# A change to a kernel

A Trainium2 kernel in raw Bass. Each change is traced through the code before it is run; then its result is given, and at the end why.

## The inputs

From the reference program:

~~~python
kernel_name = 'mk_recurrent_d1_jaxref_r4_1a1044'
_drawn_inputs = setup_inputs
def setup_inputs(seed: int=0):
    np.random.seed(seed)
    _w = jnp.asarray
    def _L0_attn_setup():
        import jax, jax.numpy as jnp
        import numpy as np
        BASE_THETA = 0.5
        K_DOP = 0.2
        K_NOR = 0.15
        K_SERO = 0.1
        DIM = 256
        key = jax.random.key(seed)
        ks = jax.random.split(key, 9)
        scale = 1.0 / np.sqrt(DIM)
        x = jax.random.normal(ks[0], (2, 512, DIM), dtype=jnp.float32)
        Wq = jax.random.normal(ks[1], (DIM, DIM), dtype=jnp.float32) * scale
        bq = jnp.zeros((DIM,), dtype=jnp.float32)
        Wk = jax.random.normal(ks[2], (DIM, DIM), dtype=jnp.float32) * scale
        bk = jnp.zeros((DIM,), dtype=jnp.float32)
        Wv = jax.random.normal(ks[3], (DIM, DIM), dtype=jnp.float32) * scale
        bv = jnp.zeros((DIM,), dtype=jnp.float32)
        Wo = jax.random.normal(ks[4], (DIM, DIM), dtype=jnp.float32) * scale
        bo = jnp.zeros((DIM,), dtype=jnp.float32)
        return {'x': x, 'Wq': Wq, 'bq': bq, 'Wk': Wk, 'bk': bk, 'Wv': Wv, 'bv': bv, 'Wo': Wo, 'bo': bo}
    _L0_attn_in = _L0_attn_setup()
    def _L0_ffn_setup():
        import jax, jax.numpy as jnp
        import numpy as np
        B, S, D, E, H = (4, 512, 256, 8, 1024)
        key = jax.random.key(seed)
        ks = jax.random.split(key, 7)
        scale_d = 1.0 / np.sqrt(D)
        scale_h = 1.0 / np.sqrt(H)
        return {'x': jax.random.normal(ks[0], (B, S, D), dtype=jnp.float32), 'Wr': jax.random.uniform(ks[1], (D, E), jnp.float32, -scale_d, scale_d), 'br': jnp.zeros((E,), jnp.float32), 'W1': jax.random.uniform(ks[2], (E, D, H), jnp.float32, -scale_d, scale_d), 'b1': jax.random.uniform(ks[3], (E, H), jnp.float32, -scale_d, scale_d), 'W2': jax.random.uniform(ks[4], (E, H, D), jnp.float32, -scale_h, scale_h), 'b2': jax.random.uniform(ks[5], (E, D), jnp.float32, -scale_h, scale_h)}
    _L0_ffn_in = _L0_ffn_setup()
    _d = {'L0_attn_x': _L0_attn_in['x'], 'L0_attn_Wq': _L0_attn_in['Wq'], 'L0_attn_bq': _L0_attn_in['bq'], 'L0_attn_Wk': _L0_attn_in['Wk'], 'L0_attn_bk': _L0_attn_in['bk'], 'L0_attn_Wv': _L0_attn_in['Wv'], 'L0_attn_bv': _L0_attn_in['bv'], 'L0_attn_Wo': _L0_attn_in['Wo'], 'L0_attn_bo': _L0_attn_in['bo'], 'L0_ffn_Wr': _L0_ffn_in['Wr'], 'L0_ffn_br': _L0_ffn_in['br'], 'L0_ffn_W1': _L0_ffn_in['W1'], 'L0_ffn_b1': _L0_ffn_in['b1'], 'L0_ffn_W2': _L0_ffn_in['W2'], 'L0_ffn_b2': _L0_ffn_in['b2']}
    _x0 = _d['L0_attn_x']
    _d['L0_attn_x'] = jax.random.normal(jax.random.fold_in(jax.random.key(seed), 1), (4, 1024, 256), dtype=_x0.dtype)
    del _x0
    return _d
def setup_inputs(seed=0):
    import zlib
    import numpy as np
    out = dict(_drawn_inputs(seed))
    spreads = {'L0_attn_bq': (0.0, 0.8),
     'L0_attn_bk': (0.0, 0.8),
     'L0_attn_bv': (0.0, 0.8),
     'L0_attn_bo': (0.0, 0.8),
     'L0_ffn_br': (0.0, 0.612)}
    factors = {'L0_attn_Wq': 4.104,
     'L0_attn_Wk': 3.927,
     'L0_attn_Wv': 3.808,
     'L0_attn_Wo': 3.193,
     'L0_ffn_Wr': 3.069,
     'L0_ffn_W1': 3.018,
     'L0_ffn_b1': 8.0,
     'L0_ffn_W2': 2.841,
     'L0_ffn_b2': 8.0}
    for name, (base, spread) in spreads.items():
        noise = np.random.default_rng([zlib.crc32(name.encode()), seed]).standard_normal(out[name].shape)
        drawn = base * np.exp(spread * noise) if base else spread * noise
        out[name] = jnp.asarray(drawn.astype(out[name].dtype))
    for name, factor in factors.items():
        out[name] = (out[name] * factor).astype(out[name].dtype)
    return out
~~~

## The kernel

This version passes the check below. Parts that the changes do not touch are left out, as marked.

~~~python
from contextlib import ExitStack
import concourse.bass as bass
from concourse import mybir
P = 128
F32 = mybir.dt.float32
F32R = mybir.dt.float32r
I32 = mybir.dt.int32
ALU = mybir.AluOpType
ACT = mybir.ActivationFunctionType
X = mybir.AxisListType.X
LN_EPS = 1e-5
BASE_THETA, K_SIGMOID, K_TANH, K_RELU = 0.5, 0.2, 0.15, 0.1
def block_attention_moe(nc, x, Wq, bq, Wk, bk, Wv, bv, Wo, bo, Wr, br, W1, b1, W2, b2, out):
    B, S, D = x.shape
    E, _, H = W1.shape
    DC = D // P
    HC = H // P
    TPB = S // P
    NT = B * TPB
    MAX_TILES = NT + E - 1
    HALF = S // 2
    AHEAD = 2
    TABLE = MAX_TILES + AHEAD
    SM = E + 2
# ... lines 25 to 31 left out
    with ExitStack() as ctx:
        def sb(name, shape, dt=F32):
            return ctx.enter_context(nc.sbuf_tensor(name, shape, dt))
        def sem(name):
            return ctx.enter_context(nc.semaphore(name))
        ps = ctx.enter_context(nc.psum_tensor("ps", [P, 8, 512], F32))
        ident = sb("ident", [P, P])
        before = sb("before", [P, P])
# ... lines 40 to 43 left out
        bias_cols = sb("bias_cols", [P, 3 * DC])
        BQ, BK, BV = 0, DC, 2 * DC
# ... lines 46 to 48 left out
        kappa = sb("kappa", [P, 1])
        r_col = sb("r_col", [P, DC])
        attn_const = sb("attn_const", [P, D])
        M_hi, M_lo = sb("M_hi", [P, DC, D], F32R), sb("M_lo", [P, DC, D], F32R)
        G_hi, G_lo = sb("G_hi", [P, DC, D], F32R), sb("G_lo", [P, DC, D], F32R)
        R_parts = sb("R_parts", [P, DC, 2, SM], F32R)
        small_w = sb("small_w", [P, DC, SM])
        xn_all = sb("xn_all", [P, NT, D])
        xn_cur = sb("xn_cur", [P, TPB, D])
        xnT_hi, xnT_lo = sb("xnT_hi", [P, DC, S], F32R), sb("xnT_lo", [P, DC, S], F32R)
# ... lines 59 to 70 left out
        x_in = [sem(f"x_in{b}") for b in range(B)]
# ... lines 72 to 74 left out
        const_pe, const_act, const_dve = sem("const_pe"), sem("const_act"), sem("const_dve")
# ... lines 76 to 78 left out
        xn_ready, xn_kept = sem("xn_ready"), sem("xn_kept")
        lnT_done, lnT_hi, lnT_lo = sem("lnT_done"), sem("lnT_hi"), sem("lnT_lo")
# ... lines 81 to 94 left out
        y_done, y_biased, y_tanh, g_ready, g_stored = (sem("y_done"), sem("y_biased"),
                                                       sem("y_tanh"), sem("g_ready"),
                                                       sem("g_stored"))
        cur_in = sem("cur_in")
        prep_done, prep_hi, prep_ready = sem("prep_done"), sem("prep_hi"), sem("prep_ready")
# ... lines 100 to 105 left out
        slot_ready = sem("slot_ready")
        g_in = [sem("g_in0"), sem("g_in1")]
# ... lines 108 to 117 stand in the diff
        logits = sb("logits", [P, 2, E, TPB])
        best = sb("best", [P, TPB])
# ... lines 120 to 131 left out
        after = sb("after", [P, E, TABLE])
# ... lines 133 to 135 left out
        with ExitStack() as experts:
            def ex(name, shape, dt=F32):
                return experts.enter_context(nc.sbuf_tensor(name, shape, dt))
# ... lines 139 to 144 left out
            b1_all = [ex(f"b1_all{i}", [P, H]) for i in range(2)]
            rowT_h, rowT_l = ex("rowT_h", [P, DC, P], F32R), ex("rowT_l", [P, DC, P], F32R)
# ... lines 147 to 153 stand in the diff
        relu_s = sb("relu_s", [P, S])
        neg_max = sb("neg_max", [P, 2, 2])
# ... lines 156 to 165 left out
        S_BANK, PT_BANK, O_BANK = 0, 4, 6
        HID_BANK, HT_BANK, ROW_BANK, Y_BANK = 0, 2, 4, 5
        JT, JU, JV = 4, 4, TPB // 2
        JOBS = JT + JU + JV
        JV0, JV1 = range(JT + JU, JT + JU + JV // 2), range(JT + JU + JV // 2, JOBS)
        def prep_ps(q):
            if q < JT + JU:
                return ps[:, S_BANK + q % 4, :]
            return ps[:, PT_BANK + q - (JT + JU), :]
        KA = K_SIGMOID / 2
        KT, KR = K_TANH / KA, K_RELU / KA
        def wait_apart(engine, semaphore, value):
            engine.wait_ge(semaphore, value)
            engine.sem_inc(passed, 1)
# ... lines 180 to 186 left out
        def _(sp):
            for first, src in ((BQ, bq), (BK, bk), (BV, bv)):
                sp.dma_start(bias_rows[first:first + DC, :], src.rearrange("(c p) -> c p", p=P)).then_inc(small_in, 16)
            for dst, src in ((wo_raw, Wo), (wk_raw, Wk), (wq_raw, Wq), (wv_raw, Wv)):
                sp.dma_start(dst[:, :, 0:D], chunked(src)).then_inc(qkvo_in, 16)
            for b in range(B):
                sp.dma_start(xn_all[:, b * TPB:(b + 1) * TPB, :],
                             x_rows[b * S:(b + 1) * S, :].rearrange("(i p) d -> p i d", p=P)
                             ).then_inc(x_in[b], 16)
            sp.dma_start(b2_all[:, :], b2.rearrange("e (a d) -> a (e d)", a=1).to_broadcast([P, E * D])
                         ).then_inc(b2_in, 16)
# ... lines 198 to 203 stand in the diff
            sp.wait_ge(scattered, 16 * NT)
            def load_row(t):
                start = sp.value_load(tile_row[0:1, bass.ds(t, 1)], min_val=0, max_val=E * REGION - P)
                sp.dma_start(row[:, :], sorted_x[bass.ds(start, P), :]).then_inc(row_in, 16)
            load_row(0)
            sp.dma_start(sorted_g[NT * P:, :].rearrange("(i p) d -> p i d", p=P),
                         zeros[:, :].rearrange("p (a d) -> p a d", a=1)
                         .to_broadcast([P, MAX_TILES - NT, D])).then_inc(tail_filled, 16)
            sp.wait_ge(rowT_done, 1)
# ... lines 213 to 221 stand in the diff
            sp.wait_ge(rowT_done, 2)
            load_row(AHEAD)
            total = sp.value_load(first_tile[0:1, E:E + 1], min_val=E, max_val=MAX_TILES)
            with sp.Fori(1, total) as t:
                wait_apart(sp, rowT_done, t + AHEAD)
                load_row(t + AHEAD)
                store_g(t - 1)
            store_g(total - 1)
            for j in range(2):
                sp.dma_start(x_tile[:, j, :], x_rows[j * P:(j + 1) * P, :]).then_inc(xt_in[j], 16)
            def batch(b, last):
                if not last:
                    sp.wait_ge(prep_done, b * JOBS + JT)
                    sp.dma_start(xn_cur[:, :, :], xn_all[:, bass.ds(b * TPB + TPB, TPB), :]
                                 ).then_inc(cur_in, 16)
                for j in range(TPB):
                    sp.wait_ge(out_ready, b * TPB + j + 1)
# ... lines 239 to 246 left out
            for j in range(2):
                sp.wait_ge(out_sent[j], 16 * NT // 2)
        @block.gpsimd
        def _(pool):
            nc.gpsimd.memset(zeros[:, :], 0.0).then_inc(zeros_ready, 1)
            nc.gpsimd.memset(ident[:, :], 0.0).then_inc(pool_step, 1)
# ... lines 253 to 292 left out
            for b in range(B):
                pool.wait_ge(slots_ready, b + 1)
                pool.wait_ge(xn_kept, b + 1)
                for i in range(b * TPB, (b + 1) * TPB):
                    pool.indirect_dma_start(sorted_x, bass.IndirectOffsetOnAxis(ap=slot_i[:, i:i + 1], axis=0),
                                            xn_all[:, i, :], None).then_inc(scattered, 16)
# ... lines 299 to 307 left out
            total = pool.value_load(first_tile[0:1, E:E + 1], min_val=E, max_val=MAX_TILES)
            wait_apart(pool, g_stored, total * 16 + 16)
# ... lines 310 to 319 left out
            def batch(b, last):
                for j in range(TPB):
# ... lines 322 to 329 left out
                    nc.gpsimd.tensor_tensor(g_tile[:, par, :], g_tile[:, par, :], x_tile[:, par, :],
                                            ALU.add).then_inc(out_ready, 1)
# ... lines 332 to 338 left out
        def _(act):
            act.dma_start(bo_row[:, :], bo.rearrange("(a d) -> a d", a=1)).then_inc(router_in, 16)
            act.dma_start(br_all[:, :], br.rearrange("(a e) -> a e", a=1).to_broadcast([P, E])).then_inc(router_in, 16)
            act.dma_start(small_w[:, :, 0:E], chunked(Wr)).then_inc(router_in, 16)
# ... lines 343 to 346 left out
                nc.scalar.activation(std[:, :], std[:, :], ACT.Sqrt).then_inc(std_ready, 1)
# ... lines 348 to 360 stand in the diff
                nc.scalar.activation(xn_all[:, bass.ds(b * TPB, TPB), :], xn_cur[:, :, :], ACT.Copy
                                     ).then_inc(xn_kept, 1)
            def high_w1(e, par):
                act.wait_ge(w1_in, e * 16 + 16)
                nc.scalar.activation(w1_hi[par][:, :, :], w1_raw[:, :, :], ACT.Copy).then_inc(w1_high, 1)
# ... lines 366 to 371 stand in the diff
            with act.Fori(1, B - 1) as b:
                ln_batch(b, True)
            ln_batch(B - 1, False)
            def row_high(t):
                act.wait_ge(rowT_done, t + 1)
                nc.scalar.activation(rowT_h[:, :, :], ps[:, ROW_BANK, 0:D].rearrange("p (c n) -> p c n", c=DC),
                                     ACT.Copy).then_inc(rowT_hi, 1)
            def gelus(t):
                for h in range(2):
# ... lines 381 to 389 stand in the diff
            gelus(0)
            row_high(1)
            def tile(t, weights=()):
                act.wait_ge(hidT_done, t * 2 + 2)
                nc.scalar.activation(hidT_h[:, HC // 2:, :], ps[:, HT_BANK + 1, :].rearrange(
                    "p (c n) -> p c n", n=P), ACT.Copy).then_inc(hidT_hi1, 1)
# ... lines 396 to 401 left out
                act.wait_ge(y_biased, t + 1)
# ... lines 403 to 417 left out
            t0, t1 = bounds(E - 1)
# ... lines 419 to 438 stand in the diff
                nc.scalar.activation(theta[:, j % 2, cols], bank, ACT.Tanh, bias=c_cur[:, 1, j:j + 1], scale=0.5)
                nc.scalar.activation(tanh_s[:, cols], bank, ACT.Tanh, bias=c_cur[:, 0, j:j + 1]
                                     ).then_inc(tanhs_done, 1)
            def relu(j, h):
                nc.scalar.activation(relu_s[:, h * HALF:(h + 1) * HALF], ps[:, S_BANK + 2 * (j % 2) + h, :], ACT.Relu,
                                     bias=c_cur[:, 0, j:j + 1], scale=KR).then_inc(acts_done, 1)
# ... lines 445 to 455 left out
            def transposed_high(n, j):
                act.wait_ge(pT_done, n * 2 + 2)
                nc.scalar.activation(pT_hi[j % 2][:, TPB // 2:, :], ps[:, PT_BANK + 1, :].rearrange(
                    "p (c n) -> p c n", n=P), ACT.Copy).then_inc(pT_hi1, 1)
            def begin_batch(nb):
                act.wait_ge(c_ready, nb + 1)
# ... lines 462 to 464 left out
            def batch(b, last):
                for j in range(TPB):
                    n = b * TPB + j
                    if j + 1 < TPB:
                        acts(n + 1, j + 1)
                        if j == 0:
                            high(b, JV1)
                        transposed_high(n, j)
                        exps(n + 1, j + 1)
                    else:
                        if not last:
                            high(b + 1, range(0, JT))
                        transposed_high(n, j)
# ... lines 478 to 484 stand in the diff
            batch(B - 1, True)
        @block.tensor
        def _(pe):
            mm = nc.tensor.matmul
            def product(dst, a_hi, a_lo, b_hi, b_lo, first, last):
                mm(dst, a_hi, b_hi, start=first, stop=False)
                mm(dst, a_hi, b_lo, start=False, stop=False)
                return mm(dst, a_lo, b_hi, start=False, stop=last)
# ... lines 493 to 495 left out
            nc.tensor.transpose(ps[:, 0, 0:nr], bias_rows[:, :], ident[0:nr, 0:nr]).then_inc(const_pe, 1)
            pe.wait_ge(qkvo_in, 16 * 4)
            for ec in range(DC):
                for fc in range(DC):
                    last = nc.tensor.transpose(ps[:, 1, ec * D + fc * P:ec * D + (fc + 1) * P],
                                               wo_raw[:, fc, ec * P:(ec + 1) * P], ident[:, :])
            last.then_inc(const_pe, 1)
# ... lines 503 to 537 stand in the diff
                        mm(dst[:, 0:SM], xnT_lo[:, k, cols], R_parts[:, k, 0, :], start=False, stop=False)
                    last = mm(dst, xnT_hi[:, 1, cols], R_parts[:, 1, :, :], start=False, stop=True)
# ... lines 540 to 550 stand in the diff
            pe.wait_ge(carry_ready, 1)
            mm(ps[:, 6, 0:E], ones[:, :], onehot[:, :, 0], start=True, stop=True).then_inc(counts_done, 1)
            def turn_row(t):
                pe.wait_ge(row_in, t * 16 + 16)
                for k in range(DC):
                    last = nc.tensor.transpose(ps[:, ROW_BANK, k * P:(k + 1) * P], row[:, k * P:(k + 1) * P],
                                               ident[:, :])
                last.then_inc(rowT_done, 1)
            def hidden(t, par):
                pe.wait_ge(rowT_ready, t + 1)
                for h in range(2):
                    for k in range(DC):
                        cols = slice(h * HALF, (h + 1) * HALF)
# ... lines 564 to 566 left out
            def tile(t, par, next_par, ends=None):
                for h in range(2):
                    pe.wait_ge(gelu_done, t * 2 + h + 1)
                    for i in range(h * 4, h * 4 + 4):
                        last = nc.tensor.transpose(ps[:, HT_BANK + h, (i % 4) * P:(i % 4 + 1) * P],
                                                   hid[:, i * P:(i + 1) * P], ident[:, :])
# ... lines 573 to 577 left out
                for i in range(HC):
                    if i % 4 == 0:
                        pe.wait_ge(hidT_ready, t * 2 + i // 4 + 1)
# ... lines 581 to 589 stand in the diff
                for par in range(2):
                    e = pair * 2 + par
# ... lines 592 to 595 left out
                        with pe.Fori(t0, t1) as t:
                            tile(t, par, par)
# ... lines 598 to 629 stand in the diff
                        rows, cols = slice(j * P, (j + 1) * P), slice(h * HALF, (h + 1) * HALF)
                        last = product(ps[:, S_BANK + 2 * (j % 2) + h, :], u_hi[:, k, rows], u_lo[:, k, rows],
                                       xnT_hi[:, k, cols], xnT_lo[:, k, cols], k == 0, k == DC - 1)
                    last.then_inc(scores_done, 1)
# ... lines 634 to 648 left out
            def first_scores(nb):
                pe.wait_ge(prep_ready, nb * JOBS + JT + JU)
                scores(nb * TPB, 0)
                prepare(nb, JV0)
            def batch(b, last_batch):
                for j in range(TPB):
                    n = b * TPB + j
                    if j + 1 < TPB:
                        scores(n + 1, j + 1)
                        if j == 0:
                            pe.wait_ge(prep_ready, b * JOBS + JT + JU + len(JV0))
# ... lines 660 to 665 left out
                    elif j > 0:
                        pe.wait_ge(pT_ready, n * 2)
                    transposes(n, j)
                    if j == 1:
                        pe.wait_ge(prep_ready, b * JOBS + JOBS)
                    if 0 < j < TPB - 1:
                        values(n - 1, j - 1)
                if not last_batch:
                    prepare(b + 1, range(JT, JT + JU))
# ... lines 675 to 682 stand in the diff
        @block.vector
        def _(dve):
# ... lines 685 to 703 left out
            v.tensor_copy(woT[:, :, :], ps[:, 1, :].rearrange("p (c f) -> p c f", c=DC)).then_inc(const_dve, 1)
            LN_STEPS, SORT_STEPS = 3, 11
            def statistics(b):
# ... lines 707 to 715 left out
                v.tensor_scalar(std[:, :], mean_var[:, :, 1], LN_EPS, None, ALU.add).then_inc(var_ready, 1)
            def normalize(b):
# ... lines 718 to 720 left out
                for i in range(TPB):
                    last = v.tensor_scalar(xn_cur[:, i, :], xn_all[:, bass.ds(b * TPB + i, 1), :],
                                           mean_var[:, i, 0:1], rstd[:, i:i + 1], ALU.subtract, ALU.mult)
                last.then_inc(xn_ready, 1)
            statistics(0)
            normalize(0)
            dve.wait_ge(const_pe, 3)
# ... lines 728 to 742 stand in the diff
            over_tiles = lambda a, n: a.rearrange("p (e a) -> p e a", a=1).to_broadcast([P, E, n])
            flat = lambda a: a[:, :, :].rearrange("p e i -> p (e i)")
            def route(b):
# ... lines 746 to 772 left out
                then(v.tensor_reduce(rank_all[:, now], by_token(rank[:, :, :]), X, ALU.add))
                then(v.scalar_tensor_tensor(slot_f[:, :], tag_all[:, now], float(REGION), rank_all[:, now],
                                            ALU.mult, ALU.add))
                v.tensor_scalar(slot_i[:, now], slot_f[:, :], float(E * REGION), None, ALU.add
                                ).then_inc(slots_ready, 1)
# ... lines 778 to 787 stand in the diff
                if left > 1:
                    dve.wait_ge(xn_kept, b + 1)
# ... lines 790 to 794 left out
            with dve.Fori(0, B - 2) as b:
                ln_batch(b, 3)
# ... lines 797 to 802 stand in the diff
                                   ).then_inc(zero_rows_ready, 1)
            step(v.tensor_scalar(tiles_i[:, 0, :], counts, float(P - 1), None, ALU.add))
            step(v.tensor_scalar(tiles_i[:, 1, :], tiles_i[:, 0, :], 7, None, ALU.arith_shift_right))
            step(v.tensor_scalar(tiles_f[:, 0, :], tiles_i[:, 1, :], 1.0, None, ALU.max))
            step(v.tensor_tensor_scan(tiles_f[:, 1, :], ones[:, 0:E], tiles_f[:, 0, :], 0.0, ALU.mult, ALU.add))
# ... lines 808 to 810 left out
            v.tensor_scalar(last_tile[:, :], tiles_f[:, 1, :], -1.0, None, ALU.add)
            v.tensor_scalar(last_used[:, :], tiles_f[:, 1, E - 1:E], -1.0, None, ALU.add)
            v.tensor_scalar(gap[:, 1:E], tiles_f[:, 0, 0:E - 1], float(-P), float(REGION), ALU.mult, ALU.add)
            step(v.tensor_tensor(tiles_f[:, 2, :], tiles_f[:, 1, :], tiles_f[:, 0, :], ALU.subtract))
            step(v.tensor_scalar(used_tile[:, :], tile_id[:, :], last_used[:, 0:1], None, ALU.min))
            step(v.tensor_tensor(after[:, :, :], over_experts(used_tile[:, :], TABLE),
                                 over_tiles(tiles_f[:, 2, :], TABLE), ALU.is_ge))
            step(v.tensor_tensor(after[:, :, :], after[:, :, :], over_tiles(gap[:, :], TABLE), ALU.mult))
            step(v.tensor_reduce(skipped[:, :], by_token(after[:, :, :]), X, ALU.add))
            v.scalar_tensor_tensor(tile_row[:, :], used_tile[:, :], float(P), skipped[:, :], ALU.mult, ALU.add
                                   ).then_inc(tables_ready, 1)
            step(v.tensor_scalar(tag_all[:, :], tag_all[:, :], float(E), None, ALU.add))
            step(v.tensor_tensor(chosen[:, :, :], over_experts(tag_all[:, :], NT), expert_id[:, :, :], ALU.is_equal))
            step(v.tensor_tensor(chosen[:, :, :], chosen[:, :, :], over_tiles(tiles_f[:, 2, :], NT), ALU.mult))
            step(v.tensor_reduce(first_slot[:, :], by_token(chosen[:, :, :]), X, ALU.add))
            v.scalar_tensor_tensor(slot_g[:, :], first_slot[:, :], float(P), rank_all[:, :], ALU.mult, ALU.add
                                   ).then_inc(slot_g_ready, 1)
            def row_low(t):
                dve.wait_ge(rowT_hi, t + 1)
                v.tensor_tensor(rowT_l[:, :, :], ps[:, ROW_BANK, 0:D].rearrange("p (c n) -> p c n", c=DC),
                                rowT_h[:, :, :].bitcast(F32), ALU.subtract).then_inc(rowT_ready, 1)
            def add_b1(t, par):
                for h in range(2):
                    cols = slice(h * HALF, (h + 1) * HALF)
# ... lines 835 to 837 left out
            def tile(t, e, next_par, ends=False):
# ... lines 839 to 852 left out
                v.tensor_tensor(y_sb[:, :], ps[:, Y_BANK, 0:D], b2_all[:, bass.ds(e * D, D)], ALU.add
                                ).then_inc(y_biased, 1)
                dve.wait_ge(y_tanh, t + 1)
# ... lines 856 to 861 stand in the diff
            row_low(0)
            add_b1(0, 0)
            row_low(1)
            with dve.Fori(0, E // 2) as pair:
                for par in range(2):
# ... lines 867 to 869 left out
                    with dve.If(t0 < t1):
# ... lines 871 to 893 stand in the diff
                                ).then_inc(c_ready, 1)
            def thetas(n, j):
                for h in range(2):
                    cols = slice(h * HALF, (h + 1) * HALF)
                    part = theta[:, j % 2, cols]
                    dve.wait_ge(tanhs_done, n * 2 + h + 1)
                    v.scalar_tensor_tensor(part, tanh_s[:, cols], KT, part, ALU.mult, ALU.add).then_inc(mixed, 1)
# ... lines 901 to 909 left out
            def finish(n, j):
# ... lines 911 to 914 left out
                v.scalar_tensor_tensor(half_s[:, j % 2, :], ps[:, O_BANK + j % 2, 0:D], rden[:, j % 2:j % 2 + 1], attn_const[:, :],
                                       ALU.mult, ALU.add).then_inc(half_s_ready, 1)
            def transposed_parts(n, j):
                dve.wait_ge(pT_done, n * 2 + 1)
                bank = [ps[:, PT_BANK + h, :].rearrange("p (c n) -> p c n", n=P) for h in range(2)]
                hi, lo = pT_hi[j % 2], pT_lo[j % 2]
                v.tensor_copy(hi[:, 0:4, :], bank[0]).then_inc(pT_hi0, 1)
                dve.wait_ge(pT_hi0, n + 1)
                v.tensor_tensor(lo[:, 0:4, :], bank[0], hi[:, 0:4, :].bitcast(F32), ALU.subtract).then_inc(pT_ready, 1)
                dve.wait_ge(pT_hi1, n + 1)
                v.tensor_tensor(lo[:, 4:8, :], bank[1], hi[:, 4:8, :].bitcast(F32), ALU.subtract).then_inc(pT_ready, 1)
            def batch(b, last):
# ... lines 927 to 937 left out
                if not last:
                    low(b + 1, range(JT, JT + JU))
                    batch_c(b + 1)
                finish(n, TPB - 1)
                if not last:
                    thetas(n + 1, 0)
                    low(b + 1, JV0)
            v.memset(v_hi[:, :, D:D + 1].bitcast(F32), 2.0)
# ... lines 946 to 952 stand in the diff
                batch(b, False)
            batch(B - 1, True)
_INS = ['L0_attn_x', 'L0_attn_Wq', 'L0_attn_bq', 'L0_attn_Wk', 'L0_attn_bk', 'L0_attn_Wv', 'L0_attn_bv', 'L0_attn_Wo',
        'L0_attn_bo', 'L0_ffn_Wr', 'L0_ffn_br', 'L0_ffn_W1', 'L0_ffn_b1', 'L0_ffn_W2', 'L0_ffn_b2']
def kernel(**inputs):
# ... lines 958 to 967 left out
    shape = tuple(inputs['L0_attn_x'].shape)
# ... lines 969 to 972 left out
~~~

## The check

Each version is built for the chip and then run in the instruction-level simulator with its race detector on. The run must end, and the outputs must be finite and agree with the reference within bounds. A version can fail by a data race, a semaphore race, a deadlock, NaN or inf, wrong values, a read of memory that it has not written, or a refusal by the build. The simulator fills memory that was never written with NaN and refuses most reads of bytes that still belong to an earlier tile.

## Change 1, to the kernel above

~~~diff
--- before.py
+++ after.py
@@ -108,10 +108,14 @@
         xt_in = [sem("xt_in0"), sem("xt_in1")]
         out_sent = [sem("out_sent0"), sem("out_sent1")]
         scaled, out_ready = sem("scaled"), sem("out_ready")
-        wq_raw, wv_raw = sb("wq_raw", [P, DC, D]), sb("wv_raw", [P, DC, D])
-        wk_raw = sb("wk_raw", [P, DC, D + 1])
-        wo_raw, woT = sb("wo_raw", [P, DC, D]), sb("woT", [P, DC, D])
-        bq_wide, bv_wide = sb("bq_wide", [P, DC, P]), sb("bv_wide", [P, DC, P])
+        with ExitStack() as constants:
+            def co(name, shape, dt=F32):
+                return constants.enter_context(nc.sbuf_tensor(name, shape, dt))
+            wq_raw, wv_raw = co("wq_raw", [P, DC, D]), co("wv_raw", [P, DC, D])
+            wk_raw = co("wk_raw", [P, DC, D + 1])
+            wo_raw, woT = co("wo_raw", [P, DC, D]), co("woT", [P, DC, D])
+            bq_wide, bv_wide = co("bq_wide", [P, DC, P]), co("bv_wide", [P, DC, P])
+        u_hi, u_lo = sb("u_hi", [P, DC, S], F32R), sb("u_lo", [P, DC, S], F32R)
         expert_id = sb("expert_id", [P, E, NT])
         tile_id = sb("tile_id", [P, TABLE])
         keep_scan = sb("keep_scan", [P, E, TPB + 1])
@@ -147,7 +151,6 @@
             hid = ex("hid", [P, H])
             hidT_h, hidT_l = ex("hidT_h", [P, HC, P], F32R), ex("hidT_l", [P, HC, P], F32R)
             y_sb, y_t, g_sb = ex("y_sb", [P, D]), ex("y_t", [P, D]), ex("g_sb", [P, D])
-        u_hi, u_lo = sb("u_hi", [P, DC, S], F32R), sb("u_lo", [P, DC, S], F32R)
         v_hi, v_lo = sb("v_hi", [P, TPB, VW], F32R), sb("v_lo", [P, TPB, VW], F32R)
         theta = sb("theta", [P, 2, S])
         tanh_s = sb("tanh_s", [P, S])
@@ -198,6 +201,9 @@
             for b in range(B):
                 sp.wait_ge(x_in[b], 16)
                 sp.sem_inc(x_ready, 1)
+            sp.wait_ge(xn_kept, B)
+            sp.wait_ge(lnT_hi, 4 * B)
+            sp.dma_start(xn_cur[:, :, :], xn_all[:, 0:TPB, :]).then_inc(cur_in, 16)
             zero_padding(sp, 0)
             sp.wait_ge(tables_ready, 1)
             sp.wait_ge(filled, 16 * E)
@@ -213,9 +219,6 @@
             load_row(1)
             sp.wait_ge(tail_filled, 16)
             sp.sem_inc(g_stored, 16)
-            sp.wait_ge(xn_kept, B)
-            sp.wait_ge(lnT_hi, 4 * B)
-            sp.dma_start(xn_cur[:, :, :], xn_all[:, 0:TPB, :]).then_inc(cur_in, 16)
             def store_g(t):
                 sp.wait_ge(g_ready, t + 1)
                 sp.dma_start(sorted_g[bass.ds(t * P, P), :], g_sb[:, :]).then_inc(g_stored, 16)
@@ -348,13 +351,13 @@
             square_root(0)
             act.wait_ge(const_pe, 3)
             for m in range(DC):
-                nc.scalar.activation(M_hi[:, m, :], ps[:, 2 + m, 0:D], ACT.Copy)
-            nc.scalar.activation(G_hi[:, :, :], ps[:, 5, :].rearrange("p (m d) -> p m d", m=DC), ACT.Copy
+                nc.scalar.activation(M_hi[:, m, :], ps[:, 4 + m, 0:D], ACT.Copy)
+            nc.scalar.activation(G_hi[:, :, :], ps[:, 7, :].rearrange("p (m d) -> p m d", m=DC), ACT.Copy
                                  ).then_inc(const_act, 1)
             def ln_batch(b, more):
                 for q in range(4):
                     act.wait_ge(lnT_done, b * 4 + q + 1)
-                    nc.scalar.activation(xnT_hi[:, q // 2, (q % 2) * HALF:(q % 2 + 1) * HALF], ps[:, q, :],
+                    nc.scalar.activation(xnT_hi[:, q % 2, (q // 2) * HALF:(q // 2 + 1) * HALF], ps[:, q, :],
                                          ACT.Copy).then_inc(lnT_hi, 1)
                 if more:
                     square_root(b + 1)
@@ -366,6 +369,20 @@
             def high_w2(e, par):
                 act.wait_ge(w2_in, e * 16 + 16)
                 nc.scalar.activation(w2_hi[par][:, :, :], w2_raw[:, :, :], ACT.Copy).then_inc(w2_high, 1)
+            def high(n_batch, jobs):
+                for q in jobs:
+                    act.wait_ge(prep_done, n_batch * JOBS + q + 1)
+                    if q < JT:
+                        nc.scalar.activation(xnT_hi[:, q // 2, (q % 2) * HALF:(q % 2 + 1) * HALF], prep_ps(q),
+                                             ACT.Copy).then_inc(prep_hi, 1)
+                    elif q < JT + JU:
+                        m, h = divmod(q - JT, 2)
+                        nc.scalar.activation(u_hi[:, m, h * HALF:(h + 1) * HALF], prep_ps(q), ACT.Identity,
+                                             bias=r_col[:, m:m + 1]).then_inc(prep_hi, 1)
+                    else:
+                        i = 2 * (q - JT - JU)
+                        nc.scalar.activation(v_hi[:, i:i + 2, 0:D], prep_ps(q).rearrange("p (i d) -> p i d", d=D),
+                                             ACT.Copy).then_inc(prep_hi, 1)
             ln_batch(0, True)
             high_w1(0, 0)
             high_w2(0, 0)
@@ -381,9 +398,11 @@
                     part = hid[:, h * HALF:(h + 1) * HALF]
                     act.wait_ge(hid_biased, t * 2 + h + 1)
                     nc.scalar.activation(part, part, ACT.Gelu).then_inc(gelu_done, 1)
+            high(0, range(0, JT))
             zero_padding(act, 1)
             high_w1(1, 1)
             high_w2(1, 1)
+            high(0, range(JT, JT + JU))
             nc.scalar.activation(warm[:, 1:2], zeros[:, 0:1], ACT.Gelu)
             act.wait_ge(tables_ready, 1)
             row_high(0)
@@ -419,20 +438,6 @@
             with act.Fori(t0, t1) as t:
                 tile(t)
             nc.scalar.activation(warm[:, 2:3], zeros[:, 0:1], ACT.Exp)
-            def high(n_batch, jobs):
-                for q in jobs:
-                    act.wait_ge(prep_done, n_batch * JOBS + q + 1)
-                    if q < JT:
-                        nc.scalar.activation(xnT_hi[:, q // 2, (q % 2) * HALF:(q % 2 + 1) * HALF], prep_ps(q),
-                                             ACT.Copy).then_inc(prep_hi, 1)
-                    elif q < JT + JU:
-                        m, h = divmod(q - JT, 2)
-                        nc.scalar.activation(u_hi[:, m, h * HALF:(h + 1) * HALF], prep_ps(q), ACT.Identity,
-                                             bias=r_col[:, m:m + 1]).then_inc(prep_hi, 1)
-                    else:
-                        i = 2 * (q - JT - JU)
-                        nc.scalar.activation(v_hi[:, i:i + 2, 0:D], prep_ps(q).rearrange("p (i d) -> p i d", d=D),
-                                             ACT.Copy).then_inc(prep_hi, 1)
             def tanhs(n, j, h):
                 bank, cols = ps[:, S_BANK + 2 * (j % 2) + h, :], slice(h * HALF, (h + 1) * HALF)
                 act.wait_ge(scores_done, n * 2 + h + 1)
@@ -478,7 +483,6 @@
                         if not last:
                             high(b + 1, range(JT, JT + JU))
                             begin_batch(b + 1)
-            high(0, range(JT + JU))
             begin_batch(0)
             with act.Fori(0, B - 1) as b:
                 batch(b, False)
@@ -503,35 +507,35 @@
             pe.wait_ge(const_dve, 1)
             for m in range(DC):
                 for ec in range(DC):
-                    mm(ps[:, 2 + m, 0:D + 1], wq_raw[:, ec, m * P:(m + 1) * P], wk_raw[:, ec, :],
+                    mm(ps[:, 4 + m, 0:D + 1], wq_raw[:, ec, m * P:(m + 1) * P], wk_raw[:, ec, :],
                        start=ec == 0, stop=ec == DC - 1)
             for m in range(DC):
                 for ec in range(DC):
-                    mm(ps[:, 4, m:m + 1], wk_raw[:, ec, m * P:(m + 1) * P], bias_cols[:, BQ + ec:BQ + ec + 1],
+                    mm(ps[:, 6, D + m:D + m + 1], wk_raw[:, ec, m * P:(m + 1) * P], bias_cols[:, BQ + ec:BQ + ec + 1],
                        start=ec == 0, stop=ec == DC - 1)
             for ec in range(DC):
-                mm(ps[:, 4, DC:DC + 1], bq_wide[:, ec, :], bias_cols[:, BK + ec:BK + ec + 1],
+                mm(ps[:, 6, D + DC:D + DC + 1], bq_wide[:, ec, :], bias_cols[:, BK + ec:BK + ec + 1],
                    start=ec == 0, stop=ec == DC - 1)
             for m in range(DC):
                 for ec in range(DC):
-                    mm(ps[:, 5, m * D:(m + 1) * D], wv_raw[:, ec, m * P:(m + 1) * P], woT[:, ec, :],
+                    mm(ps[:, 7, m * D:(m + 1) * D], wv_raw[:, ec, m * P:(m + 1) * P], woT[:, ec, :],
                        start=ec == 0, stop=ec == DC - 1)
             pe.wait_ge(router_in, 16 * 3)
             for ec in range(DC):
                 mm(ps[:, 6, 0:D], bv_wide[:, ec, :], woT[:, ec, :], start=ec == 0, stop=False)
             mm(ps[:, 6, 0:D], ones[0:1, :], bo_row[:, :], start=False, stop=True).then_inc(const_pe, 1)
-            pe.wait_ge(const_dve, 2)
             def turn_batch(b):
                 pe.wait_ge(xn_ready, b + 1)
                 for q in range(4):
-                    k, i0 = q // 2, (q % 2) * 4
+                    k, i0 = q % 2, (q // 2) * 4
                     for i in range(4):
                         last = nc.tensor.transpose(ps[:, q, i * P:(i + 1) * P],
                                                    xn_cur[:, i0 + i, k * P:(k + 1) * P], ident[:, :])
                     last.then_inc(lnT_done, 1)
             def route(b, more):
-                pe.wait_ge(lnT_lo, b * 4 + 4)
                 for i in range(TPB):
+                    if i % 4 == 0:
+                        pe.wait_ge(lnT_lo, b * 4 + i // 2 + 2)
                     cols, dst = slice(i * P, (i + 1) * P), ps[:, 4, i * 2 * SM:(i + 1) * 2 * SM]
                     mm(dst, xnT_hi[:, 0, cols], R_parts[:, 0, :, :], start=True, stop=False)
                     for k in range(DC):
@@ -540,11 +544,40 @@
                 last.then_inc(logits_done, 1)
                 if more:
                     turn_batch(b + 1)
+                else:
+                    prepare(0, range(0, JT))
                 ranks = ps[:, 5, 0:E * TPB]
                 pe.wait_ge(onehot_ready, b + 1)
                 mm(ranks, before[:, :], onehot[:, :, 1:], start=True, stop=False)
                 mm(ranks, ones[:, :], running[:, :, 0:TPB], start=False, stop=True).then_inc(ranks_done, 1)
+            def prepare(nb, jobs):
+                for q in jobs:
+                    bank = prep_ps(q)
+                    if q < JT:
+                        if q == 0:
+                            pe.wait_ge(cur_in, nb * 16 + 16)
+                        k, i0 = q // 2, (q % 2) * 4
+                        for i in range(4):
+                            last = nc.tensor.transpose(bank[:, i * P:(i + 1) * P],
+                                                       xn_cur[:, i0 + i, k * P:(k + 1) * P], ident[:, :])
+                    elif q < JT + JU:
+                        if q == JT:
+                            pe.wait_ge(prep_ready, nb * JOBS + JT)
+                        m, h = divmod(q - JT, 2)
+                        for k in range(DC):
+                            rows, cols = slice(m * P, (m + 1) * P), slice(h * HALF, (h + 1) * HALF)
+                            last = product(bank, M_hi[:, k, rows], M_lo[:, k, rows],
+                                           xnT_hi[:, k, cols], xnT_lo[:, k, cols], k == 0, k == DC - 1)
+                    else:
+                        for i in range(2):
+                            tile = 2 * (q - JT - JU) + i
+                            cols = slice(tile * P, (tile + 1) * P)
+                            for k in range(DC):
+                                last = product(bank[:, i * D:(i + 1) * D], xnT_hi[:, k, cols], xnT_lo[:, k, cols],
+                                               G_hi[:, k, :], G_lo[:, k, :], k == 0, k == DC - 1)
+                    last.then_inc(prep_done, 1)
             turn_batch(0)
+            pe.wait_ge(const_dve, 2)
             with pe.Fori(0, B - 1) as b:
                 route(b, True)
             route(B - 1, False)
@@ -581,9 +614,11 @@
                     last = product(ps[:, Y_BANK, 0:D], hidT_h[:, i, :], hidT_l[:, i, :],
                                    w2_hi[par][:, i, :], w2_lo[par][:, i, :], i == 0, i == HC - 1)
                 last.then_inc(y_done, 1)
+            prepare(0, range(JT, JT + JU))
             pe.wait_ge(tables_ready, 1)
             turn_row(0)
             pe.wait_ge(w1_split, 1)
+            pe.wait_ge(prep_ready, JT + JU)
             hidden(0, 0)
             turn_row(1)
             with pe.Fori(0, E // 2) as pair:
@@ -598,32 +633,6 @@
                     tile(t1, par, 1 - par, e)
             total = pe.value_load(first_tile[0:1, E:E + 1], min_val=E, max_val=MAX_TILES)
             wait_apart(pe, rowT_ready, total + AHEAD)
-            def prepare(nb, jobs):
-                for q in jobs:
-                    bank = prep_ps(q)
-                    if q < JT:
-                        if q == 0:
-                            pe.wait_ge(cur_in, nb * 16 + 16)
-                        k, i0 = q // 2, (q % 2) * 4
-                        for i in range(4):
-                            last = nc.tensor.transpose(bank[:, i * P:(i + 1) * P],
-                                                       xn_cur[:, i0 + i, k * P:(k + 1) * P], ident[:, :])
-                    elif q < JT + JU:
-                        if q == JT:
-                            pe.wait_ge(prep_ready, nb * JOBS + JT)
-                        m, h = divmod(q - JT, 2)
-                        for k in range(DC):
-                            rows, cols = slice(m * P, (m + 1) * P), slice(h * HALF, (h + 1) * HALF)
-                            last = product(bank, M_hi[:, k, rows], M_lo[:, k, rows],
-                                           xnT_hi[:, k, cols], xnT_lo[:, k, cols], k == 0, k == DC - 1)
-                    else:
-                        for i in range(2):
-                            tile = 2 * (q - JT - JU) + i
-                            cols = slice(tile * P, (tile + 1) * P)
-                            for k in range(DC):
-                                last = product(bank[:, i * D:(i + 1) * D], xnT_hi[:, k, cols], xnT_lo[:, k, cols],
-                                               G_hi[:, k, :], G_lo[:, k, :], k == 0, k == DC - 1)
-                    last.then_inc(prep_done, 1)
             def scores(n, j):
                 for h in range(2):
                     for k in range(DC):
@@ -675,8 +684,9 @@
                 values(n, TPB - 1)
                 if not last_batch:
                     first_scores(b + 1)
-            prepare(0, range(JT + JU))
-            first_scores(0)
+            scores(0, 0)
+            wait_apart(pe, y_biased, total)
+            prepare(0, JV0)
             with pe.Fori(0, B - 1) as b:
                 batch(b, False)
             batch(B - 1, True)
@@ -728,15 +738,15 @@
             dve.wait_ge(const_act, 1)
             dve.wait_ge(router_in, 16 * 3)
             for m in range(DC):
-                v.tensor_copy(small_w[:, m, E:E + 1], ps[:, 2 + m, D:D + 1])
-            v.tensor_copy(r_col[:, :], ps[:, 4, 0:DC])
-            v.tensor_copy(kappa[:, :], ps[:, 4, DC:DC + 1])
+                v.tensor_copy(small_w[:, m, E:E + 1], ps[:, 4 + m, D:D + 1])
+            v.tensor_copy(r_col[:, :], ps[:, 6, D:D + DC])
+            v.tensor_copy(kappa[:, :], ps[:, 6, D + DC:D + DC + 1])
             step(v.tensor_scalar(attn_const[:, :], ps[:, 6, 0:D], 0.5, None, ALU.mult))
             step(v.tensor_copy(R_parts[:, :, 0, :], small_w[:, :, :]))
             v.tensor_tensor(R_parts[:, :, 1, :], small_w[:, :, :], R_parts[:, :, 0, :].bitcast(F32), ALU.subtract)
             for m in range(DC):
-                v.tensor_tensor(M_lo[:, m, :], ps[:, 2 + m, 0:D], M_hi[:, m, :].bitcast(F32), ALU.subtract)
-            v.tensor_tensor(G_lo[:, :, :], ps[:, 5, :].rearrange("p (m d) -> p m d", m=DC),
+                v.tensor_tensor(M_lo[:, m, :], ps[:, 4 + m, 0:D], M_hi[:, m, :].bitcast(F32), ALU.subtract)
+            v.tensor_tensor(G_lo[:, :, :], ps[:, 7, :].rearrange("p (m d) -> p m d", m=DC),
                             G_hi[:, :, :].bitcast(F32), ALU.subtract).then_inc(const_dve, 1)
             by_token = lambda a: a.rearrange("p e i -> p i e")
             over_experts = lambda a, n: a.rearrange("p (a i) -> p a i", a=1).to_broadcast([P, E, n])
@@ -778,10 +788,27 @@
                 assert count[0] == SORT_STEPS
             def low_ln(b):
                 for q in range(4):
-                    cols = slice((q % 2) * HALF, (q % 2 + 1) * HALF)
+                    cols = slice((q // 2) * HALF, (q // 2 + 1) * HALF)
                     dve.wait_ge(lnT_hi, b * 4 + q + 1)
-                    v.tensor_tensor(xnT_lo[:, q // 2, cols], ps[:, q, :], xnT_hi[:, q // 2, cols].bitcast(F32),
+                    v.tensor_tensor(xnT_lo[:, q % 2, cols], ps[:, q, :], xnT_hi[:, q % 2, cols].bitcast(F32),
                                     ALU.subtract).then_inc(lnT_lo, 1)
+            def low(nb, jobs):
+                for q in jobs:
+                    dve.wait_ge(prep_hi, nb * JOBS + q + 1)
+                    if q < JT:
+                        cols = slice((q % 2) * HALF, (q % 2 + 1) * HALF)
+                        v.tensor_tensor(xnT_lo[:, q // 2, cols], prep_ps(q), xnT_hi[:, q // 2, cols].bitcast(F32),
+                                        ALU.subtract).then_inc(prep_ready, 1)
+                    elif q < JT + JU:
+                        m, h = divmod(q - JT, 2)
+                        cols = slice(h * HALF, (h + 1) * HALF)
+                        v.scalar_tensor_tensor(u_lo[:, m, cols], prep_ps(q), r_col[:, m:m + 1],
+                                               u_hi[:, m, cols].bitcast(F32), ALU.add, ALU.subtract
+                                               ).then_inc(prep_ready, 1)
+                    else:
+                        i = 2 * (q - JT - JU)
+                        v.tensor_tensor(v_lo[:, i:i + 2, 0:D], prep_ps(q).rearrange("p (i d) -> p i d", d=D),
+                                        v_hi[:, i:i + 2, 0:D].bitcast(F32), ALU.subtract).then_inc(prep_ready, 1)
             dve.wait_ge(masks_ready, 4)
             def ln_batch(b, left):
                 low_ln(b)
@@ -797,6 +824,7 @@
             ln_batch(B - 2, 2)
             ln_batch(B - 1, 1)
             dve.sem_inc(carry_ready, 1)
+            low(0, range(0, JT))
             dve.wait_ge(counts_done, 1)
             counts = ps[:, 6, 0:E]
             v.scalar_tensor_tensor(zero_row[:, :], expert_id[:, :, 0], float(REGION), counts, ALU.mult, ALU.add
@@ -856,6 +884,7 @@
                 dve.wait_ge(g_stored, t * 16 + 16)
                 v.scalar_tensor_tensor(g_sb[:, :], y_t[:, :], 1.0, y_sb[:, :], ALU.add, ALU.mult
                                        ).then_inc(g_ready, 1)
+            low(0, range(JT, JT + JU))
             dve.wait_ge(slot_g_ready, 1)
             dve.wait_ge(b2_in, 16)
             dve.wait_ge(b1_ready, 1)
@@ -871,23 +900,6 @@
                         with dve.Fori(t0, t1) as t:
                             tile(t, e, par)
                     tile(t1, e, 1 - par, True)
-            def low(nb, jobs):
-                for q in jobs:
-                    dve.wait_ge(prep_hi, nb * JOBS + q + 1)
-                    if q < JT:
-                        cols = slice((q % 2) * HALF, (q % 2 + 1) * HALF)
-                        v.tensor_tensor(xnT_lo[:, q // 2, cols], prep_ps(q), xnT_hi[:, q // 2, cols].bitcast(F32),
-                                        ALU.subtract).then_inc(prep_ready, 1)
-                    elif q < JT + JU:
-                        m, h = divmod(q - JT, 2)
-                        cols = slice(h * HALF, (h + 1) * HALF)
-                        v.scalar_tensor_tensor(u_lo[:, m, cols], prep_ps(q), r_col[:, m:m + 1],
-                                               u_hi[:, m, cols].bitcast(F32), ALU.add, ALU.subtract
-                                               ).then_inc(prep_ready, 1)
-                    else:
-                        i = 2 * (q - JT - JU)
-                        v.tensor_tensor(v_lo[:, i:i + 2, 0:D], prep_ps(q).rearrange("p (i d) -> p i d", d=D),
-                                        v_hi[:, i:i + 2, 0:D].bitcast(F32), ALU.subtract).then_inc(prep_ready, 1)
             def batch_c(nb):
                 v.tensor_copy(c_cur[:, 0, :], c_all[:, bass.ds(nb * TPB, TPB)])
                 v.tensor_scalar(c_cur[:, 1, :], c_all[:, bass.ds(nb * TPB, TPB)], 0.5, None, ALU.mult
@@ -946,7 +958,6 @@
             v.memset(v_hi[:, :, D + 1:VW].bitcast(F32), 0.0)
             v.memset(v_lo[:, :, D:VW].bitcast(F32), 0.0)
             batch_c(0)
-            low(0, range(JT + JU))
             thetas(0, 0)
             low(0, JV0)
             with dve.Fori(0, B - 1) as b:
~~~

### Trace

1. Hunks in order.
 - Allocation: seven weight buffers move into a `constants` stack that closes at once. `u_hi`, `u_lo` are allocated next and leave the region behind `experts`.
 - SP: the `cur_in` load of `xn_cur` moves ahead of `zero_padding(sp, 0)`.
 - ACT: M/G sources become banks 4, 5, 7. The `ln_batch` index becomes `q % 2`, `q // 2`. `high` moves up and is called for JT and JU before the experts.
 - PE: constant products use banks 4 to 7. The `const_dve` wait moves after `turn_batch(0)`. `route` waits in halves. `prepare` for JT and JU moves up, a `prep_ready` wait is added before `hidden(0, 0)`, and the tail becomes `scores(0, 0)`, a `y_biased` wait, `prepare(0, JV0)`.
 - DVE: bank numbers, `low_ln` index, and `low` moved up and called in two early pieces.

2. Sizes, with S=1024, D=256, DC=2, NT=32, TPB=8, E=8. The constants take 5 buffers of about 2 KiB (`wk_raw` 2056 bytes) plus two of 1024: 4·2048+2056+2048 = 12296 bytes. `u_hi`+`u_lo` take 2·8192 = 16384. The part under `experts` grows by about 4 KiB and the part behind `experts` shrinks. Lines 25 to 70 and 139 to 144 hide much of the layout, so the total cannot be formed. Visible large items plus plausible expert weights lie near the 208 KiB that the Trainium skill's SBUF page calls usable, so space remains a residual risk without a finding.

3. Can `u_hi` overwrite a constant still being read? The first write is ACT `high(0, range(JT, JT+JU))` after `prep_done` ≥ 5. That increment is on PE, after all constant matmuls. The Trainium skill's TensorE page says that matmuls start and complete in program order. `u_lo` follows `prep_hi`. The DMA writes are waited by `pe.wait_ge(qkvo_in, 16 * 4)`, and DVE's `woT` write by `const_dve`. The wide buffers' writers are left out, but PE reads them before this point. Closed.

4. Constant banks. M needs 257 columns in each of banks 4, 5. G fills bank 7 with 512. Bank 6 holds columns 256, 257, 258 and later 0:256. Do the starts in bank 6 damage one another? Each two-step group ends before the next starts, and a start clears bits, not data; the last group is 0:256 and nothing accumulates into 256 to 258 afterwards. DVE reads `ps[:, 6, D:D + DC]` and `D + DC`, which match. ACT reads 4, 5, 7 and DVE reads after `const_act`, so the two do not meet in a bank.

5. `turn_batch(0)` now runs before `const_dve` 2 and writes banks 0 to 3. Earlier users are bank 0 (bias transpose) and bank 1 (`woT`). PE has passed `pe.wait_ge(const_dve, 1)`, whose increment sits on the copy from bank 1. Bank 0's reader is in lines 685 to 703, presumably; its result `bias_cols` must exist before the matmuls that follow that same wait. Banks 2, 3 are fresh. `route(0)` writes bank 4 only after `const_dve` 2, attached to the last constant read, `G_lo`. DVE's `normalize(0)` precedes its wait for `const_pe` 3, and PE makes all its `const_pe` increments before `turn_batch(0)`, so `xn_ready` 1 comes without a cycle.

6. The half waits. q=0,1 hold chunks 0,1 of tokens 0 to 511; q=2,3 hold the other half. PE, ACT and DVE all use `q % 2` for the chunk and `q // 2` for the half. `b * 4 + i // 2 + 2` gives 4b+2 at i=0 and 4b+4 at i=4: exactly the needed halves. At b=3: 14 and 16. `turn_batch(b + 1)` follows the 4b+4 wait, so banks 0 to 3 have been read by ACT and DVE. ACT's next write of `xnT_hi` follows `lnT_done`, hence this route's PE reads.

7. Does PE deadlock in `route(B - 1, False)` at `cur_in` ≥ 16? SP needs `xn_kept` 4 and `lnT_hi` 16. ACT's last `ln_batch` gives both, needing only PE transposes already issued. SP's preceding lines need only `x_in`, and SP's printed part has no weight load delayed by these waits. The ranks matmul then waits for the DMA, and DVE waits for ranks, but the DMA needs neither. `xn_cur` is free: its readers are PE (covered by `lnT_hi`) and the ACT copy (`xn_kept`); `xn_all` batch 0 is only read by the scatter. Closed.

8. JT jobs write banks 0 to 3, all released by `lnT_lo` 16. ACT `high(0, JT)` stands directly after `ln_batch(B - 1, False)` and before `zero_padding(act, 1)`. DVE `low(0, JT)` stands before `counts_done`. Thus DVE needs `prep_hi` 4, ACT needs `prep_done` 4, and PE supplies it before ranks. `zero_padding` on ACT needs counts later and blocks none of these. The writes of `xnT_hi`/`xnT_lo` follow PE's route reads by queue order and `prep_done`.

9. JU jobs: PE waits `prep_ready` 4, then writes banks 0 to 3. `r_col`, `M_lo` were written before `const_dve` 2, which PE passed. ACT reaches `high(0, JU)` after `high_w1(1, 1)` and `high_w2(1, 1)`; DVE's `low(0, JU)` is after the tables. PE waits `prep_ready` 8 before `hidden(0, 0)`. Can expert 1's weights depend on `hidden(0, 0)`? `row_high(0)` follows those copies on ACT both before and after, and `hidden(0)` needs `rowT_ready` from it, so a dependence would already be a cycle. The new DVE stall could matter only if DVE released `w1_raw` after it; the next printed DVE lines are waits and `row_low(0)`, which itself needs ACT past those copies. SP's `rowT_done` 1 comes from `turn_row(0)`, still ahead of the new wait. No cycle follows.

10. HID banks 0, 1 against JU: `hidden(0, 0)` comes after `prep_ready` 8, so both ACT and DVE have read them. ROW bank 4 was used for logits, finished before the tables.

11. After the experts, `scores(0, 0)` writes banks 0, 1. The last reader is DVE's `add_b1` for the extra row tile. PE waits `rowT_ready` ≥ total+2, the count of `row_low(total + 1)`. The prologue order `row_low(0)`, `add_b1(0, 0)`, `row_low(1)` puts `add_b1(total)` ahead of it if the tile body follows it; lines 839 to 852 are hidden. The replaced `prepare(0, …)` wrote bank 0 after the same wait.

12. `prepare(0, JV0)` writes banks 4, 5. Bank 4's last reader is that `row_low`; bank 5's is the Y add carrying `y_biased`. Counts 1 to total are made by tiles 0 to total-1, and PE waits for total. `prep_ready` next needs 10 at j=0, supplied by `low(0, JV0)`.

13. Overlay behind `experts` shifts down 16 KiB. `scores_done` no longer implies DVE's final g step. ACT writes `theta`, `tanh_s`, `relu_s` only after its own last tile, whose line `act.wait_ge(y_biased, t + 1)` precedes. Remaining expert accesses are ACT's final Tanh, which reads `y_sb` and writes `y_t`, DVE's final read of `y_t`, `y_sb`, its `g_sb` write, and SP's store. Those three buffers are the last allocated in `experts`, behind `b1_all`, `rowT`, `hid` and `hidT` (22 KiB) and the weights; `v`, `theta`, `tanh_s`, `relu_s` cover about the first 33 KiB. Two split pairs of 8 KiB weights alone push y beyond 60 KiB. PE weight reads precede `scores` in order. `v_hi` is written by ACT after `y_biased`, or by DVE's own memset after its last tile. No overlap results.

14. Names: `prepare`, `high`, `low`, `scores` are all defined before their first call; operands and engines are unchanged in kind.

15. No fault found. The riskiest new access is `prepare(0, JV0)` into bank 5, closed by `wait_apart(pe, y_biased, total)`; next is the u/constants overlay, closed by PE order and `prep_done`. What remains is unseen space and hidden tile order. The forecast is a pass.

Verdict before the run: it passes the check (chance of passing: 82 in 100).

### Result

The version passed the check.

## Why change 1 passed

A near version failed with a data race:

~~~text
PsumBankConflict: PSUM bank conflict (core 0): PE WRITE(ps) and the earlier DVE READ(ps) both use PSUM bank 5, partitions 0-31, and nothing orders them: the earlier instruction is DVE instruction #524 and engine PE is only synchronized with DVE instructions through #523.
Prior Instruction I-4201 : DVE TensorTensor out=[dt.float32@y_sb_set:[[256, 128], [1, 256]]] in=[dt.float32@ps_set+2560:[[4096, 128], [1, 256]], dt.float32@b2_all_set:R[DVE_tmp_4206][[2048, 128], [1, 256]]] op=AluOpType.add  update:S[y_biased]++1
[cut]
~~~

From that version to this one:

~~~diff
--- before.py
+++ after.py
@@ -685,5 +685,7 @@
                 if not last_batch:
                     first_scores(b + 1)
-            first_scores(0)
+            scores(0, 0)
+            wait_apart(pe, y_biased, total)
+            prepare(0, JV0)
             with pe.Fori(0, B - 1) as b:
                 batch(b, False)
@@ -823,4 +825,5 @@
             ln_batch(B - 1, 1)
             dve.sem_inc(carry_ready, 1)
+            low(0, range(0, JT))
             dve.wait_ge(counts_done, 1)
             counts = ps[:, 6, 0:E]
@@ -845,5 +848,4 @@
             v.scalar_tensor_tensor(tile_row[:, :], used_tile[:, :], float(P), skipped[:, :], ALU.mult, ALU.add
                                    ).then_inc(tables_ready, 1)
-            low(0, range(0, JT))
             step(v.tensor_scalar(tag_all[:, :], tag_all[:, :], float(E), None, ALU.add))
             step(v.tensor_tensor(chosen[:, :, :], over_experts(tag_all[:, :], NT), expert_id[:, :, :], ALU.is_equal))
~~~

The riskiest spot is PSUM bank 5. `Y_BANK` is 5, and `prepare(0, JV0)` runs jobs 8 and 9, which `prep_ps` places in banks 4 and 5.

In the kernel before the change, `low(0, range(JT + JU))` stood after DVE's expert tiles. `first_scores(0)` waits for `prep_ready` 8, so that wait also proved that DVE had finished its last read of bank 5. The change moves the eight increments ahead of the tiles: `prep_ready` 8 is met before `hidden(0, 0)` and proves nothing about the tiles any more.

PE's remaining join, `wait_apart(pe, rowT_ready, total + AHEAD)`, counts `row_low`, which releases bank 4, but not the Y add.

The near version still had `first_scores(0)`. Its message names a PE write against the DVE `TensorTensor` that reads `ps_set+2560`, which is 5·512, with `b2_all`, and updates `y_biased`: the line `v.tensor_tensor(y_sb[:, :], ps[:, Y_BANK, 0:D], ...)`. PE was synchronized only through #523, one short of #524. The PE line is not printed; likely it is job 9.

`wait_apart(pe, y_biased, total)` supplies the order: that add increments `y_biased` once per tile, and PE waits for all `total`. The rule is in the message (nothing orders two engines on one bank) and in the Trainium skill's PSUM page, which says such a collision is a hardware error.

The trace in hindsight. The forecast was right. Step 12 decided it: jobs of JV0 use banks 4 and 5, and `y_biased` 1 to total covers the Y add. Step 11 gave the cover for bank 4.

Step 13 has a false sum: "Two split pairs of 8 KiB weights alone push y beyond 60 KiB". Two pairs are four buffers, 32 KiB; with the 22 KiB counted there that is 54 KiB. This still exceeds the 33 KiB that the step counts for `v`, `theta`, `tanh_s` and `relu_s`.

Step 2 (space), step 5 ("presumably", the reader of bank 0), step 11 (tile order) and step 13 (layout) rested on left-out lines. The pass settles that space sufficed and that no race was reported in this run; it settles nothing about the chip.

To carry over. When work is moved ahead of a loop, check what its late semaphore counts also proved about that loop: here `prep_ready` had covered the last read of `Y_BANK`, and another wait that covers that read had to replace it; this version waits on the semaphore of that read.
